# A change to a kernel

A Trainium2 kernel in raw Bass. Each change is traced through the code before it is run; then its result is given, and at the end why.

## The inputs

The reference program's inputs, by name, type and shape:

~~~text
x: float32 [16, 128, 256]
ctx_2048: float32 [16, 128, 256]
g_xattn: float32 [1]
g_ffn: float32 [1]
L0_xattn_gamma: float32 []
L0_ffn_gate_w: float32 [256, 768]
L0_ffn_up_w: float32 [256, 768]
L0_ffn_down_w: float32 [768, 256]
L0_ffn_gate_scale: float32 [768]
L0_ffn_up_scale: float32 [768]
L0_ffn_down_scale: float32 [256]
~~~

## The kernel

This version passes the check below.

~~~python
import concourse.bass as bass
from concourse import mybir
from contextlib import ExitStack
NB = 16
D = 128
L = 256
NH = 8
DH = D // NH
P = 128
LT = L // P
NPART = 3
GB = P // DH
NG = NB // GB
HH = NH // 2
NPROD = 6
RUNS = [(0, 3, 0), (3, 2, 1), (5, 1, 2)]
KS = DH * NPROD
SAVES = [(0, 0, 8), (1, 0, 4), (1, 4, 8), (2, 0, 8), (3, 0, 8)]
MAXROWS = 2
RING = 4
QUAD = 4
SLOTW = 32
I = 768
IT = I // P
HT = L // P
CH = 4
NCH = NB // CH
TOK = CH * P
EPS = 1e-5
E4M3_MIN_EXP = 2.0 ** -6
E4M3_MAGIC = 1.5 * 2.0 ** 20
def build(nc, x, ctx, g_xattn, g_ffn, gamma, gate_w, up_w, down_w, gate_scale, up_scale, down_scale, out):
    f32, f32r, bf16, f16, u32 = (mybir.dt.float32, mybir.dt.float32r, mybir.dt.bfloat16,
                                 mybir.dt.float16, mybir.dt.uint32)
    ALU = mybir.AluOpType
    ACT = mybir.ActivationFunctionType
    AX = mybir.AxisListType
    es = ExitStack()
    with es:
        def sb(name, shape, dt=f32):
            return es.enter_context(nc.sbuf_tensor(name, shape, dt))
        def sem(name):
            return es.enter_context(nc.semaphore(name))
        def sems(name, n=RING):
            return [sem(f"{name}{j}") for j in range(n)]
        parts_scr = nc.dram_tensor("parts_scr", (2, NB, DH, NPART, NH, L), bf16, kind="Internal").ap()
        u_scr = nc.dram_tensor("u_scr", (NB, QUAD, P // QUAD, 2, L), f32, kind="Internal").ap()
        r_scr = nc.dram_tensor("r_scr", (NB, 2, QUAD, L), f32, kind="Internal").ap()
        ident = sb("ident", [P, P])
        x_sb = sb("x_sb", [P, NG * NH, L])
        c_sb = sb("c_sb", [P, NG * NH, L])
        xn = sb("xn", [P, NH, L])
        rest = sb("rest", [P, HH, L])
        parts = sb("parts", [P, 2, NPART, NH, L], bf16)
        ctx_t = sb("ctx_t", [P, RING, L])
        st = sb("st", [P, RING, 2, NH, L], bf16)
        q_st, k_st = st[:, :, 0], st[:, :, 1]
        neg_max = sb("neg_max", [P, 2, QUAD * LT])
        max_t = sb("max_t", [QUAD * LT, 2, MAXROWS, P], bf16)
        p_t = sb("p_t", [P, 2, NH, LT * L])
        rest_v = p_t[:, 1, 0:2, :].rearrange("p a l -> p (a l)").rearrange("p (h l) -> p h l", h=HH)
        v_t = sb("v_t", [P, 2, LT, NH, SLOTW])
        u_sb = sb("u_sb", [P, 2, 2, L])
        s_sp = sb("s_sp", [P, GB * NH * L // P])
        r_sp = sb("r_sp", [P, GB * NH * L // P])
        u_n, r_n = c_sb[:, 0:NH, :], c_sb[:, NH:2 * NH, :]
        stats = sb("stats", [P, NB, 6])
        mv = sb("mv", [P, NB, 2])
        veps = sb("veps", [P, NB])
        rstd = sb("rstd", [P, NB])
        mhalf = sb("mhalf", [P, NB])
        gates = sb("gates", [P, 3])
        tanhs = sb("tanhs", [P, 2])
        c_att = sb("c_att", [P, 1])
        gs = sb("gs", [P, IT])
        us = sb("us", [P, IT])
        gs_half = sb("gs_half", [P, IT])
        gus = sb("gus", [P, IT])
        ds_row = sb("ds_row", [P, L])
        w_all = sb("w_all", [P, 3, HT * I])
        held = parts[:].rearrange("p m c h l -> p (m c h l)")
        x_t = held[:, 0:NCH * 2 * HT * TOK].bitcast(f16).rearrange("p (c a t n) -> p c a t n", c=NCH, a=2, t=HT)
        w_exp = held[:, held.shape[1] - 3 * 2 * HT * I:].bitcast(f32).rearrange("p (m n) -> p m n", m=3)
        w_gu = sb("w_gu", [P, 2, HT * I], f16)
        wg, wu = (w_gu[:, m].rearrange("p (t n) -> p t n", t=HT) for m in range(2))
        wd = sb("wd", [P, IT, L], f32r)
        def as_parts(ap):
            return ap.bitcast(bf16).rearrange("p (c h l) -> p c h l", c=NPART, h=HH)
        q_parts, k_parts = ([parts[:, m, :, 0:HH], parts[:, m, :, HH:NH]] for m in range(2))
        k_parts += [as_parts(w_all[:, n]) for n in range(2)]
        q_parts += [as_parts(w_all[:, 2]), as_parts(w_gu[:].rearrange("p m n -> p (m n)"))]
        xn2 = xn[:, 0:CH, :]
        th, ga, fu = (p_t[:, 0, 2 * m:2 * m + 2, :] for m in range(3))
        f_hi = sb("f_hi", [P, IT, TOK], f32r)
        f_lo = sb("f_lo", [P, IT, TOK], f32r)
        yo, o_sb = p_t[:, 1, 0:2, :], p_t[:, 1, 2:4, :]
        zeros = sb("zeros", [1, TOK], f16)
        ps = es.enter_context(nc.psum_tensor("ps", [P, 8, 512], f32))
        PS_S, PS_ST, PS_U, PS_M = 0, 4, 6, 7
        NSB, NTB = 4, 2
        PS_GU, PS_T, PS_Y = 0, 4, 6
        PS_T0 = 2
        WD = 2
        x_in = sems("x_in", 2 * NG)
        c_in = sems("c_in", 2 * NG)
        ctx_in = sems("ctx_in")
        gates_in = sem("gates_in")
        scales_in = sem("scales_in")
        w_in = sems("w_in", 3)
        consts = sem("consts")
        ones_set = sem("ones_set")
        veps_ok = sem("veps_ok")
        rstd_ok = sem("rstd_ok")
        tanh_ok = sem("tanh_ok")
        coef_ok = sem("coef_ok")
        xn_ok = sem("xn_ok")
        q_split = sem("q_split")
        q_hi = sem("q_hi")
        q_rest = sem("q_rest")
        q_last = sem("q_last")
        k_hi = sem("k_hi")
        k_rest = sem("k_rest")
        k_split = sem("k_split")
        scr_out = sems("scr_out", len(SAVES))
        q_in = sems("q_in")
        k_in = sems("k_in")
        k_first = sem("k_first")
        mx_in = [sems(f"mx_in{q}_") for q in range(2)]
        s_ok = sem("s_ok")
        max_ok = sem("max_ok")
        mt_ok = sem("mt_ok")
        mt_hi = sem("mt_hi")
        mt_split = sem("mt_split")
        st_ok = sem("st_ok")
        exp_ok = sem("exp_ok")
        vt_ok = sem("vt_ok")
        vt_sb = sem("vt_sb")
        pv_ok = sem("pv_ok")
        u_ok = sem("u_ok")
        u_out = sems("u_out")
        u_in = sems("u_in", NG)
        sum_in = sems("sum_in", NG)
        rec_ok = sem("rec_ok")
        rec_out = sems("rec_out", NG)
        rec_in = sems("rec_in", NG)
        att_ok = sem("att_ok")
        x1_ok = sem("x1_ok")
        dve = sem("dve_order")
        pool_o = sem("pool_order")
        taken = sems("taken", 2)
        w_exp_ok = sem("w_exp_ok")
        w_and = sem("w_and")
        w_sum = sem("w_sum")
        w_ok = sem("w_ok")
        v2_ok = sem("v2_ok")
        r2_ok = sem("r2_ok")
        n2_ok = sem("n2_ok")
        t_ok = sem("t_ok")
        hi_ok = sem("hi_ok")
        lo_ok = sem("lo_ok")
        gu_ok = sem("gu_ok")
        th_ok = sem("th_ok")
        fu_ok = sem("fu_ok")
        fh_ok = sem("fh_ok")
        fl_ok = sem("fl_ok")
        y_ok = sem("y_ok")
        o_ok = sem("o_ok")
        out_ok = sem("out_ok")
        n2_stats = sem("n2_stats")
        n2_aggr = sem("n2_aggr")
        ga_ok = sem("ga_ok")
        yo_ok = sem("yo_ok")
        block = es.enter_context(nc.Block())
        def load_half(eng, src, dst, done, n):
            g = n // 2
            for h in range(HH * (n % 2), HH * (n % 2 + 1)):
                eng.dma_start(dst[:, NH * g + h, :], src[GB * g:GB * (g + 1), DH * h:DH * (h + 1), :]
                              ).then_inc(done[n], 16)
        def load_stack(eng, b, s, m, done):
            for c, count, part in RUNS:
                first_part, nparts = (0, count) if m else (part, 1)
                src = parts_scr[m, bass.ds(b, 1), :, first_part:first_part + nparts].rearrange(
                    "a d c h l -> (a c) d (h l)")
                if nparts < count:
                    src = src.broadcast_to([count, DH, NH * L])
                eng.dma_start(st[DH * c:DH * (c + count), s, m].rearrange("p h l -> p (h l)"), src
                              ).then_inc(done, 16)
        STACK = 16 * len(RUNS)
        def slot_free(eng, i, k):
            if has(i, k, -1):
                eng.wait_ge(st_ok, NH * (RING * i + k))
        def saved(eng, i, k):
            if first(i):
                for n in {0: (2,), 3: (3, 4)}.get(k, ()):
                    eng.wait_ge(scr_out[n], 32)
        def has(i, k, off):
            return not isinstance(i, int) or 0 <= RING * i + k + off < NB
        def apart(eng, which):
            eng.sem_inc(taken[which], 1)
        def first(i):
            return isinstance(i, int) and i == 0
        def final(i):
            return isinstance(i, int) and i == NB // RING - 1
        def rs(i, k, off):
            return i + (k + off) // RING, (k + off) % RING
        def steps(eng, step):
            for k in range(RING):
                step(0, k)
            with eng.Fori(1, NB // RING - 1) as i:
                for k in range(RING):
                    step(i, k)
            for k in range(RING):
                step(NB // RING - 1, k)
            step(NB // RING, 0)
        @block.sync
        def _(sp):
            def load_ctx(b, slot):
                sp.dma_start(ctx_t[:, slot, :], ctx[bass.ds(b, 1)].rearrange("a p l -> (a p) l")
                             ).then_inc(ctx_in[slot], 16)
            def save(n):
                half, b0, b1 = SAVES[n]
                g, h = half // 2, HH * (half % 2)
                for m, src, done, count in ((0, q_parts[half], *((q_last, 1) if half == 3 else (q_split, half + 1))),
                                            (1, k_parts[half], k_split, half + 1)):
                    sp.wait_ge(done, count)
                    dst = parts_scr[m, GB * g + b0:GB * g + b1, :, :, h:h + HH, :].rearrange(
                        "b d c h l -> (b d) c (h l)")
                    sp.dma_start(dst, src[DH * b0:DH * b1].rearrange("p c h l -> p c (h l)")).then_inc(scr_out[n], 16)
            def load_maxima(i, k, off, quad):
                r, s = rs(i, k, off)
                sp.wait_ge(mt_split, 2 * (RING * r + s) + quad + 1)
                for part in range(MAXROWS):
                    dst = q_st[KS + part:KS + part + 1, s, QUAD * quad:QUAD * (quad + 1)]
                    sp.dma_start(dst.rearrange("p h l -> p (h l)"),
                                 max_t[:, quad, part, :]).then_inc(mx_in[quad][s], 16)
            load_half(sp, x, x_sb, x_in, 0)
            load_half(sp, ctx, c_sb, c_in, 1)
            load_half(sp, x, x_sb, x_in, 1)
            load_ctx(0, 0)
            for dst, src in ((gates[:, 0:1], g_xattn), (gates[:, 1:2], g_ffn), (gates[:, 2:3], gamma)):
                sp.dma_start(dst, src.rearrange("(a c) -> a c", c=1).broadcast_to([P, 1])).then_inc(gates_in, 16)
            load_half(sp, ctx, c_sb, c_in, 2)
            load_half(sp, x, x_sb, x_in, 2)
            save(0)
            load_half(sp, ctx, c_sb, c_in, 3)
            save(1)
            load_half(sp, x, x_sb, x_in, 3)
            for n in range(2):
                sp.wait_ge(scr_out[n], 32)
            load_stack(sp, 0, 0, 0, q_in[0])
            load_stack(sp, 0, 0, 1, k_first)
            save(2)
            for b in (1, 2):
                load_stack(sp, b, b, 0, q_in[b])
            load_ctx(1, 1)
            save(3)
            load_maxima(0, 0, 0, 0)
            load_maxima(0, 0, 0, 1)
            for b in range(2, RING):
                load_ctx(b, b)
            def load_sums(g):
                for b in range(GB * g, GB * (g + 1)):
                    sp.wait_ge(u_out[b % RING], 16 * (b // RING + 1))
                for half in range(2):
                    sp.dma_start(s_sp[64 * half:64 * (half + 1), :], u_scr[GB * g:GB * (g + 1), :, 0, half, :]
                                 ).then_inc(sum_in[g], 16)
            def load_heads(g, half):
                if half == 0:
                    if g:
                        sp.wait_ge(x1_ok, 2)
                    else:
                        sp.wait_ge(k_split, 2 * NG)
                for j in range(QUAD):
                    sp.dma_start(u_n[:, QUAD * half + j, :], u_scr[GB * g:GB * (g + 1), j, 1:1 + DH, half, :]
                                 ).then_inc(u_in[g], 16)
            def save_reciprocals(g):
                sp.wait_ge(rec_ok, g + 1)
                for half in range(2):
                    sp.dma_start(r_scr[GB * g:GB * (g + 1), half].rearrange("b j l -> b (j l)"),
                                 r_sp[64 * half:64 * (half + 1), :]).then_inc(rec_out[g], 16)
            def load_reciprocals(g):
                sp.wait_ge(rec_out[g], 32)
                src = r_scr[GB * g:GB * (g + 1)].rearrange("b f j l -> b (f j l)")
                src = src.rearrange("b (a n) -> b a n", a=1).broadcast_to([GB, DH, NH * L])
                sp.dma_start(r_n.rearrange("p h l -> p (h l)"), src).then_inc(rec_in[g], 16)
            def step(i, k):
                b = RING * i + k
                if has(i, k, 1):
                    load_maxima(i, k, 1, 0)
                if has(i, k, -1):
                    r, s = rs(i, k, -1)
                    sp.wait_ge(u_ok, b)
                    sp.dma_start(u_scr[bass.ds(b - 1, 1)].rearrange("a j r f l -> (a j r) (f l)"),
                                 u_sb[:, s % 2].rearrange("p f l -> p (f l)")).then_inc(u_out[s], 16)
                if has(i, k, 4):
                    sp.wait_ge(vt_ok, b + 1)
                    load_ctx(b + 4, k)
                if has(i, k, 3):
                    slot_free(sp, i, k)
                    load_stack(sp, b + 3, (k + 3) % RING, 0, q_in[(k + 3) % RING])
                if has(i, k, 1):
                    load_maxima(i, k, 1, 1)
                if first(i) and k == 0:
                    save(4)
                saved(sp, i, k)
                if final(i) and k == 0:
                    load_sums(0)
                    load_heads(0, 0)
                if final(i) and k == 1:
                    save_reciprocals(0)
                    load_heads(0, 1)
                    load_reciprocals(0)
            steps(sp, step)
            load_sums(1)
            load_heads(1, 0)
            save_reciprocals(1)
            load_heads(1, 1)
            load_reciprocals(1)
            def store(c, g, h):
                sp.wait_ge(o_ok, c + 1)
                for q in range(CH):
                    src = o_sb.rearrange("p a n -> p (a n)")[:, L * q:L * (q + 1)]
                    sp.dma_start(out[GB * g:GB * (g + 1), DH * (h + q):DH * (h + q + 1), :], src).then_inc(out_ok, 16)
            for c in range(NCH):
                store(c, c * CH // NH, c * CH % NH)
            sp.wait_ge(out_ok, 16 * NB)
        @block.gpsimd
        def _(pool):
            n_pool = [0]
            def link(ins):
                n_pool[0] += 1
                ins.then_inc(pool_o, 1)
                pool.wait_ge(pool_o, n_pool[0])
            load_half(pool, ctx, c_sb, c_in, 0)
            link(nc.gpsimd.memset(v_t[:].rearrange("p a t h c -> p (a t h c)"), 0.0))
            nc.gpsimd.memset(v_t[:].rearrange("p a t h c -> p (a t h) c")[:, :, 0:1], 1.0).then_inc(consts, 1)
            link(nc.gpsimd.memset(ident[:], 0.0))
            nc.gpsimd.affine_select(out=ident[:], in_=ident[:], compare_op=ALU.not_equal, fill=1.0, base=0,
                                    pattern=[[-1, P]], channel_multiplier=1).then_inc(consts, 1)
            nc.gpsimd.memset(mhalf[:], -0.5).then_inc(consts, 1)
            nc.gpsimd.memset(zeros[:], 0.0).then_inc(consts, 1)
            pool.wait_ge(consts, 4)
            def rstd_half(n):
                pool.wait_ge(veps_ok, n + 1)
                at = slice(HH * n, HH * (n + 1))
                nc.gpsimd.tensor_tensor(rstd[:, at], veps[:, at], mhalf[:, at], ALU.pow).then_inc(rstd_ok, 1)
            def heads(n):
                return slice(HH * (n % 2), HH * (n % 2 + 1))
            def flat(ap):
                return ap.rearrange("p h l -> p (h l)")
            def k_low(n):
                k, part = flat(c_sb[:, HH * n:HH * (n + 1), :]), k_parts[n]
                pool.wait_ge(k_hi, 2 * n + 1)
                pool.wait_ge(c_in[n], 16 * HH)
                if n:
                    pool.wait_ge(k_split, n)
                nc.gpsimd.tensor_tensor(flat(rest[:]), k, flat(part[:, 0]), ALU.subtract).then_inc(k_rest, 1)
                if n < 3:
                    rstd_half(n)
                pool.wait_ge(k_hi, 2 * n + 2)
                nc.gpsimd.tensor_tensor(flat(part[:, 2]), flat(rest[:]), flat(part[:, 1]),
                                        ALU.subtract).then_inc(k_split, 1)
            for n in range(2 * NG):
                k_low(n)
            for n in range(2):
                pool.wait_ge(scr_out[n], 32)
            for b in (1, 2):
                load_stack(pool, b, b, 1, k_in[b])
            rstd_half(3)
            pool.wait_ge(q_hi, 1)
            pool.wait_ge(k_split, 2 * NG)
            part = q_parts[3]
            nc.gpsimd.tensor_tensor(flat(rest[:]), flat(xn[:, heads(3), :]), flat(part[:, 0]),
                                    ALU.subtract).then_inc(q_rest, 1)
            pool.wait_ge(q_hi, 2)
            nc.gpsimd.tensor_tensor(flat(part[:, 2]), flat(rest[:]), flat(part[:, 1]),
                                    ALU.subtract).then_inc(q_last, 1)
            def rounded(m):
                raw, exp = (a[:, bass.ds(m, 1), :].rearrange("p a n -> p (a n)") for a in (w_all, w_exp))
                to = wd[:].rearrange("p t n -> p (t n)")
                if m is not WD:
                    to = w_gu[:, bass.ds(m, 1), :].rearrange("p a n -> p (a n)")
                pool.wait_ge(w_exp_ok, m + 1)
                nc.gpsimd.tensor_tensor(raw, raw, exp, ALU.add).then_inc(w_sum, 1)
                pool.wait_ge(w_sum, m + 1)
                nc.gpsimd.tensor_tensor(to, raw, exp, ALU.subtract).then_inc(w_ok, 1)
            def attention(g, n):
                pool.wait_ge(u_in[g], 128)
                pool.wait_ge(rec_in[g], 16)
                u = flat(u_n[:, heads(n), :])
                nc.gpsimd.tensor_tensor(u, u, flat(r_n[:, heads(n), :]), ALU.mult).then_inc(att_ok, 1)
            def rstd_chunk(c):
                pool.wait_ge(v2_ok, CH * (c + 1))
                nc.gpsimd.tensor_tensor(rstd[:, bass.ds(CH * c, CH)], veps[:, bass.ds(CH * c, CH)],
                                        mhalf[:, 0:CH], ALU.pow).then_inc(r2_ok, 1)
            def load_weight(m, w):
                src = w.rearrange("(t p) n -> p t n", p=P)
                pool.dma_start(w_all[:, m].rearrange("p (t n) -> p t n", t=src.shape[1]), src).then_inc(w_in[m], 16)
            def step(i, k):
                b = RING * i + k
                if has(i, k, 3):
                    slot_free(pool, i, k)
                    load_stack(pool, b + 3, (k + 3) % RING, 1, k_in[(k + 3) % RING])
                saved(pool, i, k)
                if first(i) and k == 3:
                    load_weight(0, gate_w)
                    load_weight(1, up_w)
                if final(i):
                    if k == 0:
                        load_weight(WD, down_w)
                        for dst, src in ((gs, gate_scale), (us, up_scale)):
                            pool.dma_start(dst[:], src.rearrange("(t p) -> p t", p=P),
                                           allow_slow_non_contiguous=True).then_inc(scales_in, 16)
                        pool.dma_start(ds_row[:], down_scale.rearrange("(a c) -> a c", a=1).broadcast_to([P, L])
                                       ).then_inc(scales_in, 16)
                if not isinstance(i, int) and k == 1:
                    rounded(i - 1)
                if final(i) and k == 1:
                    rounded(WD)
                if final(i) and k == 2:
                    attention(0, 0)
                    attention(0, 1)
                    rstd_chunk(0)
            steps(pool, step)
            def result(c):
                pool.wait_ge(yo_ok, c + 1)
                if not isinstance(c, int) or c > 0:
                    pool.wait_ge(out_ok, 16 * CH * c)
                x1 = x_sb[:, bass.ds(CH * c, CH), :].rearrange("p h l -> p (h l)")
                nc.gpsimd.tensor_tensor(o_sb.rearrange("p a n -> p (a n)"), yo.rearrange("p a n -> p (a n)"), x1,
                                        ALU.add).then_inc(o_ok, 1)
            def chunk(c, start, last):
                for it in range(IT):
                    n = IT * c + it
                    pool.wait_ge(fh_ok, n + 1)
                    nc.gpsimd.tensor_tensor(f_lo[:, it, :], fu[:, it % 2, :], f_hi[:, it, :].bitcast(f32),
                                            ALU.subtract).then_inc(fl_ok, 1)
                    if it == 0 and not last:
                        rstd_chunk(c + 1)
                    if it == 3 and not start:
                        result(c - 1)
                    if it >= 4 and start:
                        attention(1, it - 4)
            chunk(0, True, False)
            with pool.Fori(1, NCH - 1) as c:
                chunk(c, False, False)
            chunk(NCH - 1, False, True)
            result(NCH - 1)
        @block.scalar
        def _(act):
            for n in range(2 * NG):
                at, part = slice(HH * n, HH * (n + 1)), k_parts[n]
                act.wait_ge(c_in[n], 16 * HH)
                nc.scalar.copy(part[:, 0], c_sb[:, at, :]).then_inc(k_hi, 1)
                act.wait_ge(k_rest, n + 1)
                nc.scalar.copy(part[:, 1], rest[:]).then_inc(k_hi, 1)
            act.wait_ge(gates_in, 48)
            nc.scalar.activation(tanhs[:], gates[:, 0:2], ACT.Tanh).then_inc(tanh_ok, 1)
            def v_out(i, k, off):
                r, s = rs(i, k, off)
                b = RING * r + s
                act.wait_ge(vt_ok, b + 1)
                act.wait_ge(consts, 4)
                if has(i, k, off - 2):
                    act.wait_ge(pv_ok, b - 1)
                src = ps[:, PS_M, 0:LT * P].rearrange("p (t h d) -> p t h d", t=LT, h=NH)
                nc.scalar.copy(v_t[:, s % 2, :, :, 1:1 + DH], src).then_inc(vt_sb, 1)
            v_out(0, 0, 0)
            part = q_parts[3]
            act.wait_ge(xn_ok, NH * NG)
            nc.scalar.copy(part[:, 0], xn[:, HH:NH, :]).then_inc(q_hi, 1)
            act.wait_ge(q_rest, 1)
            nc.scalar.copy(part[:, 1], rest[:]).then_inc(q_hi, 1)
            def step(i, k):
                b = RING * i + k
                for h in range(NH):
                    if has(i, k, 0):
                        act.wait_ge(st_ok, NH * b + h + 1)
                        if h == 0 and has(i, k, -2):
                            act.wait_ge(pv_ok, b - 1)
                        nc.scalar.activation(p_t[:, k % 2, h, :], ps[:, PS_ST + h % NTB, :], ACT.Exp,
                                             scale=DH ** -0.5).then_inc(exp_ok, 1)
                    if h == 3 and has(i, k, -1):
                        r, s = rs(i, k, -1)
                        act.wait_ge(pv_ok, b)
                        if has(i, k, -3):
                            r3, s3 = rs(i, k, -3)
                            act.wait_ge(u_out[s3], 16 * (r3 + 1))
                        nc.scalar.copy(u_sb[:, s % 2].rearrange("p f l -> p (f l)"), ps[:, PS_U, :]).then_inc(u_ok, 1)
                    if h == 4 and has(i, k, 1):
                        v_out(i, k, 1)
            steps(act, step)
            def chunk_high(c, bank=PS_T):
                act.wait_ge(t_ok, c + 1)
                nc.scalar.copy(x_t[:, bass.ds(c, 1), 0].rearrange("p c t n -> p (c t) n"),
                               ps[:, bank:bank + HT, :]).then_inc(hi_ok, 1)
            def gate_tanh(n, it, start):
                act.wait_ge(gu_ok, n + 1)
                if not start:
                    act.wait_ge(ga_ok, n - 1)
                nc.scalar.activation(th[:, it % 2, :], ps[:, PS_GU + 2 * (it % 2), :], ACT.Tanh,
                                     scale=gs_half[:, it:it + 1]).then_inc(th_ok, 1)
            def fused_high(n, it):
                act.wait_ge(fu_ok, n + 1)
                nc.scalar.copy(f_hi[:, it, :], fu[:, it % 2, :]).then_inc(fh_ok, 1)
            def chunk(c, start, last):
                for it in range(IT):
                    n = IT * c + it
                    gate_tanh(n, it, start and it < 2)
                    if it > 0 or not start:
                        fused_high(n - 1, (it - 1) % IT)
                    if it == 4 and not last:
                        chunk_high(c + 1)
            chunk_high(0, PS_T0)
            act.wait_ge(coef_ok, 1)
            chunk(0, True, False)
            with act.Fori(1, NCH - 1) as c:
                chunk(c, False, False)
            chunk(NCH - 1, False, True)
            fused_high(IT * NCH - 1, IT - 1)
        @block.vector
        def _(v):
            n_dve = [0]
            def link(ins):
                n_dve[0] += 1
                ins.then_inc(dve, 1)
                v.wait_ge(dve, n_dve[0])
            def stats_half(n):
                tiles = range(HH * n, HH * (n + 1))
                v.wait_ge(x_in[n], 16 * HH)
                for t in tiles:
                    last = nc.vector.bn_stats(stats[:, t, :], x_sb[:, t, :])
                link(last)
                for t in tiles:
                    last = nc.vector.bn_aggr(mv[:, t, :], stats[:, t, :])
                link(last)
                at = slice(HH * n, HH * (n + 1))
                nc.vector.tensor_scalar(veps[:, at], mv[:, at, 1], EPS, None, ALU.add).then_inc(veps_ok, 1)
            def normalise_half(n):
                v.wait_ge(rstd_ok, n + 1)
                if n >= 2:
                    v.wait_ge(q_split, n - 1)
                for t in range(HH * n, HH * (n + 1)):
                    nc.vector.tensor_scalar(xn[:, t % NH, :], x_sb[:, t, :], mv[:, t, 0:1], rstd[:, t:t + 1],
                                            ALU.subtract, ALU.mult).then_inc(xn_ok, 1)
            def split_half(n):
                at = slice(HH * (n % 2), HH * (n % 2 + 1))
                part = q_parts[n]
                v.wait_ge(xn_ok, HH * (n + 1))
                if n:
                    v.wait_ge(q_split, n)
                link(nc.vector.tensor_copy(part[:, 0], xn[:, at, :]))
                link(nc.vector.tensor_tensor(rest_v, xn[:, at, :], part[:, 0], ALU.subtract))
                link(nc.vector.tensor_copy(part[:, 1], rest_v))
                nc.vector.tensor_tensor(part[:, 2], rest_v, part[:, 1], ALU.subtract).then_inc(q_split, 1)
            nc.vector.memset(st[KS:KS + 32, :, 1].rearrange("p s h l -> p s (h l)").bitcast(u32), 0x3F803F80
                             ).then_inc(ones_set, 1)
            stats_half(0)
            normalise_half(0)
            stats_half(1)
            split_half(0)
            normalise_half(1)
            split_half(1)
            stats_half(2)
            normalise_half(2)
            split_half(2)
            v.wait_ge(tanh_ok, 1)
            link(nc.vector.tensor_tensor(c_att[:], tanhs[:, 0:1], gates[:, 2:3], ALU.mult))
            def coefficients():
                v.wait_ge(scales_in, 48)
                nc.vector.tensor_scalar(ds_row[:], ds_row[:], tanhs[:, 1:2], None, ALU.mult)
                nc.vector.tensor_scalar(gs_half[:], gs[:], 0.5, None, ALU.mult).then_inc(coef_ok, 1)
                v.wait_ge(coef_ok, 1)
                link(nc.vector.tensor_tensor(gus[:], gs_half[:], us[:], ALU.mult))
            def reduce_max(n, before, h, quad):
                v.wait_ge(s_ok, n + 1)
                if h == 0 and before is not None:
                    v.wait_ge(mt_ok, before)
                nc.vector.tensor_reduce(neg_max[:, quad, LT * h:LT * (h + 1)],
                                        ps[:, PS_S + h, :].rearrange("p (t l) -> p t l", t=LT),
                                        axis=AX.X, op=ALU.max, negate=True).then_inc(max_ok, 1)
            def split_max(i, k, off, quad):
                r, s = rs(i, k, off)
                b = RING * r + s
                v.wait_ge(mt_ok, 2 * b + quad + 1)
                if has(i, k, off - 1):
                    r1, s1 = rs(i, k, off - 1)
                    v.wait_ge(mx_in[quad][s1], 32 * (r1 + 1))
                src = ps[0:QUAD * LT, PS_M, 0:P]
                nc.vector.tensor_copy(max_t[:, quad, 0, :], src).then_inc(mt_hi, 1)
                v.wait_ge(mt_hi, 2 * b + quad + 1)
                nc.vector.tensor_tensor(max_t[:, quad, 1, :], src, max_t[:, quad, 0, :],
                                        ALU.subtract).then_inc(mt_split, 1)
            for idx in range(8):
                reduce_max(idx, None, idx % 4, idx // 4)
                if idx == 5:
                    split_max(0, 0, 0, 0)
            stats_half(3)
            normalise_half(3)
            for idx in range(8, 12):
                reduce_max(idx, 1, idx % 4, 0)
                if idx == 9:
                    split_max(0, 0, 0, 1)
            def step(i, k):
                b = RING * i + k
                for n in range(8):
                    if has(i, k, 1 if n < 4 else 2):
                        reduce_max(8 * b + 12 + n, 2 * b + 2 + n // 4, n % 4, 1 if n < 4 else 0)
                    if n == 1 and has(i, k, 1):
                        split_max(i, k, 1, 0)
                    if n == 6 and has(i, k, 1):
                        split_max(i, k, 1, 1)
            def binades(m):
                raw, exp = (a[:, bass.ds(m, 1), :].rearrange("p a n -> p (a n)") for a in (w_all, w_exp))
                for n in (WD,) if m is WD else range(WD):
                    v.wait_ge(w_in[n], 16)
                nc.vector.tensor_scalar(exp.bitcast(u32), raw.bitcast(u32), 0x7F800000, None,
                                        ALU.bitwise_and).then_inc(w_and, 1)
                v.wait_ge(w_and, m + 1)
                nc.vector.tensor_scalar(exp, exp, E4M3_MIN_EXP, E4M3_MAGIC, ALU.max, ALU.mult).then_inc(w_exp_ok, 1)
            def reciprocals(g):
                v.wait_ge(sum_in[g], 32)
                if g:
                    v.wait_ge(rec_out[g - 1], 32)
                nc.vector.reciprocal(r_sp[:], s_sp[:]).then_inc(rec_ok, 1)
            def add_attention(g, n):
                v.wait_ge(att_ok, 2 * g + n + 1)
                at = slice(HH * n, HH * (n + 1))
                xh = x_sb[:, NH * g + HH * n:NH * g + HH * (n + 1), :].rearrange("p h l -> p (h l)")
                nc.vector.scalar_tensor_tensor(xh, u_n[:, at, :].rearrange("p h l -> p (h l)"), c_att[:, 0:1], xh,
                                               ALU.mult, ALU.add).then_inc(x1_ok, 1)
            def norm_chunk(c):
                v.wait_ge(x1_ok, c + 1)
                for q in range(CH):
                    t = CH * c + q
                    nc.vector.bn_stats(stats[:, q, :], x_sb[:, bass.ds(t, 1), :].rearrange("p a l -> p (a l)")
                                       ).then_inc(n2_stats, 1)
                for q in range(CH):
                    v.wait_ge(n2_stats, CH * c + q + 1)
                    apart(v, 1)
                    nc.vector.bn_aggr(mv[:, q, :], stats[:, q, :]).then_inc(n2_aggr, 1)
                v.wait_ge(n2_aggr, CH * c + CH)
                nc.vector.tensor_scalar(veps[:, bass.ds(CH * c, CH)], mv[:, 0:CH, 1], EPS, None,
                                        ALU.add).then_inc(v2_ok, CH)
            def norm_apply(c):
                v.wait_ge(r2_ok, c + 1)
                if not isinstance(c, int) or c > 0:
                    v.wait_ge(t_ok, c)
                for q in range(CH):
                    t = CH * c + q
                    nc.vector.tensor_scalar(xn2[:, q, :], x_sb[:, bass.ds(t, 1), :].rearrange("p a l -> p (a l)"),
                                            mv[:, q, 0:1], rstd[:, bass.ds(t, 1)],
                                            ALU.subtract, ALU.mult).then_inc(n2_ok, 1)
            def chunk_low(c, bank=PS_T):
                v.wait_ge(hi_ok, c + 1)
                hi, lo = (x_t[:, bass.ds(c, 1), part].rearrange("p c t n -> p (c t) n") for part in range(2))
                nc.vector.tensor_tensor(lo, ps[:, bank:bank + HT, :], hi, ALU.subtract).then_inc(lo_ok, 1)
            def step_v(i, k):
                if not isinstance(i, int) and k == 1:
                    binades(i - 1)
                if final(i):
                    if k == 1:
                        binades(WD)
                        coefficients()
                    if k == 2:
                        reciprocals(0)
                    if k == 3:
                        add_attention(0, 0)
                        norm_chunk(0)
                        norm_apply(0)
                        add_attention(0, 1)
                step(i, k)
            steps(v, step_v)
            chunk_low(0, PS_T0)
            def scale_out(c):
                v.wait_ge(y_ok, c + 1)
                if not isinstance(c, int) or c > 0:
                    v.wait_ge(o_ok, c)
                nc.vector.tensor_tensor(yo.rearrange("p a (b l) -> p a b l", b=2),
                                        ps[:, PS_Y:PS_Y + 2, :].rearrange("p a (b l) -> p a b l", b=2),
                                        ds_row[:].rearrange("p (a b l) -> p a b l", a=1, b=1).broadcast_to([P, 2, 2, L]),
                                        ALU.mult).then_inc(yo_ok, 1)
            def chunk(c, start, last):
                for it in range(IT):
                    n = IT * c + it
                    v.wait_ge(th_ok, n + 1)
                    nc.vector.scalar_tensor_tensor(ga[:, it % 2, :], th[:, it % 2, :], 1.0,
                                                   ps[:, PS_GU + 2 * (it % 2), :], ALU.add, ALU.mult).then_inc(ga_ok, 1)
                    v.wait_ge(ga_ok, n + 1)
                    if it >= 2 or not start:
                        v.wait_ge(fl_ok, n - 1)
                    nc.vector.scalar_tensor_tensor(fu[:, it % 2, :], ps[:, PS_GU + 2 * (it % 2) + 1, :],
                                                   gus[:, it:it + 1], ga[:, it % 2, :],
                                                   ALU.mult, ALU.mult).then_inc(fu_ok, 1)
                    if it == 0 and not last:
                        norm_chunk(c + 1)
                    if start and it == 1:
                        reciprocals(1)
                    if it == 2 and not start:
                        scale_out(c - 1)
                    if it == 3 and not last:
                        norm_apply(c + 1)
                    if it == 4 and not last:
                        chunk_low(c + 1)
                    if start and it == 5:
                        add_attention(1, 0)
                        add_attention(1, 1)
            chunk(0, True, False)
            with v.Fori(1, NCH - 1) as c:
                chunk(c, False, False)
            chunk(NCH - 1, False, True)
            scale_out(NCH - 1)
        @block.tensor
        def _(pe):
            def scores(idx, r, s, h):
                if not isinstance(idx, int) or idx >= NSB:
                    pe.wait_ge(max_ok, idx - NSB + 1)
                for t in range(LT):
                    last = nc.tensor.matmul(ps[:, PS_S + h % NSB, L * t:L * (t + 1)],
                                            q_st[0:KS, s, h, P * t:P * (t + 1)], k_st[0:KS, s, h, :],
                                            start=True, stop=True)
                last.then_inc(s_ok, 1)
            def scores_t(i, k, h):
                b = RING * i + k
                if h % QUAD == 0:
                    pe.wait_ge(mx_in[h // QUAD][k], 32 * (i + 1))
                if h >= NTB or has(i, k, -1):
                    pe.wait_ge(exp_ok, NH * b + h - NTB + 1)
                for t in range(LT):
                    last = nc.tensor.matmul(ps[:, PS_ST + h % NTB, L * t:L * (t + 1)],
                                            k_st[0:KS + MAXROWS, k, h, P * t:P * (t + 1)],
                                            q_st[0:KS + MAXROWS, k, h, :], start=True, stop=True)
                last.then_inc(st_ok, 1)
            def transpose_max(i, k, off, quad):
                r, s = rs(i, k, off)
                b = RING * r + s
                pe.wait_ge(max_ok, 8 * b + 4 * (quad + 1))
                if quad == 0:
                    if has(i, k, off - 1):
                        pe.wait_ge(mt_split, 2 * b)
                    pe.wait_ge(vt_sb, b if has(i, k, off - 1) else 1)
                else:
                    pe.wait_ge(mt_split, 2 * b + 1)
                    pe.wait_ge(vt_sb, b + 1)
                nc.tensor.transpose(ps[0:QUAD * LT, PS_M, 0:P], neg_max[:, quad, :], ident[:]).then_inc(mt_ok, 1)
            def transpose_ctx(i, k, off):
                r, s = rs(i, k, off)
                b = RING * r + s
                pe.wait_ge(ctx_in[s], 16 * (r + 1))
                if has(i, k, off - 1):
                    pe.wait_ge(mt_split, 2 * b + 1)
                for t in range(LT):
                    last = nc.tensor.transpose(ps[:, PS_M, P * t:P * (t + 1)], ctx_t[:, s, P * t:P * (t + 1)], ident[:])
                last.then_inc(vt_ok, 1)
            def weighted(i, k, off, quad, t):
                r, s = rs(i, k, off)
                b = RING * r + s
                if t == 0:
                    pe.wait_ge(exp_ok, NH * b + QUAD * (quad + 1))
                    if quad == 0:
                        pe.wait_ge(vt_sb, b + 1)
                        if has(i, k, off - 1):
                            pe.wait_ge(u_ok, b)
                for j in range(QUAD):
                    h = QUAD * quad + j
                    last = nc.tensor.matmul(ps[32 * j:32 * (j + 1), PS_U, L * quad:L * (quad + 1)],
                                            v_t[:, s % 2, t, h, :], p_t[:, s % 2, h, L * t:L * (t + 1)],
                                            start=(t == 0), stop=(t == LT - 1))
                if quad == 1 and t == LT - 1:
                    last.then_inc(pv_ok, 1)
            def transposes(c, bank=PS_T):
                pe.wait_ge(n2_ok, CH * (c + 1))
                for q in range(CH):
                    for ht in range(HT):
                        last = nc.tensor.transpose(ps[:, bank + ht, P * q:P * (q + 1)],
                                                   xn2[:, q, P * ht:P * (ht + 1)], ident[:])
                last.then_inc(t_ok, 1)
            pe.wait_ge(consts, 4)
            transpose_ctx(0, 0, 0)
            pe.wait_ge(q_in[0], STACK)
            pe.wait_ge(k_first, STACK)
            for idx in range(8):
                scores(idx, 0, 0, idx)
                if idx == 5:
                    transpose_max(0, 0, 0, 0)
            pe.wait_ge(q_in[1], STACK)
            pe.wait_ge(k_in[1], STACK)
            for idx in range(8, 12):
                scores(idx, 0, 1, idx - 8)
                if idx == 9:
                    transpose_max(0, 0, 0, 1)
            pe.wait_ge(ones_set, 1)
            def step(i, k):
                b = RING * i + k
                for h in range(NH):
                    if has(i, k, 0):
                        scores_t(i, k, h)
                    if final(i) and k == RING - 1 and h == HH:
                        pe.wait_ge(max_ok, NH * NB)
                        transposes(0, PS_T0)
                    off = 1 if h < QUAD else 2
                    if has(i, k, off):
                        r, s = rs(i, k, off)
                        if h == QUAD:
                            pe.wait_ge(q_in[s], STACK * (r + 1))
                            pe.wait_ge(k_in[s], STACK * (r if s == 0 else r + 1))
                        scores(8 * b + 12 + h, r, s, (h + QUAD) % NH)
                    if h == 0 and has(i, k, 1):
                        transpose_max(i, k, 1, 0)
                    if h in (1, 2) and has(i, k, -1):
                        weighted(i, k, -1, 1, h - 1)
                    if h == 3 and has(i, k, 1):
                        transpose_ctx(i, k, 1)
                    if h in (5, 6) and has(i, k, 0):
                        weighted(i, k, 0, 0, h - 5)
                    if h == 7 and has(i, k, 1):
                        transpose_max(i, k, 1, 1)
            steps(pe, step)
            def gate_up(c, it, start):
                n = IT * c + it
                if it == 0:
                    pe.wait_ge(lo_ok, c + 1)
                if it >= 2 or not start:
                    pe.wait_ge(fu_ok, n - 1)
                for m, w in enumerate((wg, wu)):
                    for j in range(2 * HT):
                        ht, part = j // 2, j % 2
                        last = nc.tensor.matmul(ps[:, PS_GU + 2 * (it % 2) + m, :], w[:, ht, P * it:P * (it + 1)],
                                                x_t[:, bass.ds(c, 1), part, ht, :].rearrange("p c n -> p (c n)"),
                                                start=(j == 0), stop=(j == 2 * HT - 1))
                last.then_inc(gu_ok, 1)
            def down(c, it):
                pe.wait_ge(fl_ok, IT * c + it + 1)
                if it == 0 and (not isinstance(c, int) or c > 0):
                    pe.wait_ge(yo_ok, c)
                if it == 0:
                    for n in range(CH // 2):
                        nc.tensor.matmul(ps[:, PS_Y + n, :], zeros[:, 0:P], zeros[:], start=True, stop=False)
                for q in range(CH):
                    for part, f in enumerate((f_hi, f_lo)):
                        last = nc.tensor.matmul(ps[:, PS_Y + q // 2, L * (q % 2):L * (q % 2 + 1)],
                                                f[:, it, P * q:P * (q + 1)], wd[:, it, :],
                                                start=False, stop=(it == IT - 1 and part == 1 and q % 2 == 1))
                if it == IT - 1:
                    last.then_inc(y_ok, 1)
            pe.wait_ge(u_ok, NB)
            pe.wait_ge(mt_split, 2 * NB)
            pe.wait_ge(exp_ok, NH * NB)
            pe.wait_ge(w_ok, 3)
            def chunk(c, start, last):
                for it in range(IT):
                    gate_up(c, it, start)
                    if it >= 3:
                        down(c, it - 3)
                    elif not start:
                        down(c - 1, it + 3)
                    if it == 4 and not last:
                        transposes(c + 1)
            chunk(0, True, False)
            with pe.Fori(1, NCH - 1) as c:
                chunk(c, False, False)
            chunk(NCH - 1, False, True)
            for it in range(3, IT):
                down(NCH - 1, it)
_INS = ["x", "ctx_2048", "g_xattn", "g_ffn", "L0_xattn_gamma", "L0_ffn_gate_w", "L0_ffn_up_w", "L0_ffn_down_w",
        "L0_ffn_gate_scale", "L0_ffn_up_scale", "L0_ffn_down_scale"]
def kernel(**inputs):
    import numpy as np
    import concourse.bacc as bacc
    from concourse import mybir
    from concourse.bass_utils import run_bass_kernel_spmd
    nc = bacc.Bacc("TRN2", target_bir_lowering=False, num_devices=1)
    arrays, args = {}, []
    for name in _INS:
        a = np.ascontiguousarray(inputs[name])
        if a.ndim == 0:
            a = a.reshape(1)
        arrays[f"in_{name}"] = a
        args.append(nc.dram_tensor(f"in_{name}", a.shape, mybir.dt.from_np(a.dtype), kind="ExternalInput").ap())
    shape = (NB, D, L)
    result = nc.dram_tensor("out_x", shape, mybir.dt.float32, kind="ExternalOutput").ap()
    build(nc, *args, result)
    r = run_bass_kernel_spmd(nc, [arrays], core_ids=[0])
    return r.results[0]["out_x"]
~~~

## The check

Each version is built for the chip and then run in the instruction-level simulator with its race detector on. The run must end, and the outputs must be finite and agree with the reference within bounds. A version can fail by a data race, a semaphore race, a deadlock, NaN or inf, wrong values, a read of memory that it has not written, or a refusal by the build. The simulator fills memory that was never written with NaN and refuses most reads of bytes that still belong to an earlier tile. The race detector takes semaphore waits and drains, with what follows from them, as order. Queue order serves between TensorE's matmuls and transposes, except in the row-tile case below; on another engine it does not order a compute instruction's write after an earlier compute instruction's read, whatever the distance. It also counts as data races, when nothing orders them, two engines on one PSUM bank and 32-partition quadrant, reads included; two matmuls from different row tiles of one tiling mode into one bank and quadrant; and two Pool instructions in which different Q7 cores both read or both write the same 16 partitions, the cores being counted from each operand's start partition. A wait on an engine's compute instruction covers its earlier compute instructions. Most reads of SBUF or PSUM bytes last written under another tensor's name are refused, padding included.

## Change 1, to the kernel above

~~~diff
--- before.py
+++ after.py
@@ -278,11 +278,13 @@
                 for half in range(2):
                     sp.dma_start(r_scr[GB * g:GB * (g + 1), half].rearrange("b j l -> b (j l)"),
                                  r_sp[64 * half:64 * (half + 1), :]).then_inc(rec_out[g], 16)
-            def load_reciprocals(g):
-                sp.wait_ge(rec_out[g], 32)
-                src = r_scr[GB * g:GB * (g + 1)].rearrange("b f j l -> b (f j l)")
-                src = src.rearrange("b (a n) -> b a n", a=1).broadcast_to([GB, DH, NH * L])
-                sp.dma_start(r_n.rearrange("p h l -> p (h l)"), src).then_inc(rec_in[g], 16)
+            def load_reciprocals(g, half):
+                if half == 0:
+                    sp.wait_ge(rec_out[g], 32)
+                src = r_scr[GB * g:GB * (g + 1), half].rearrange("b j l -> b (j l)")
+                src = src.rearrange("b (a n) -> b a n", a=1).broadcast_to([GB, DH, HH * L])
+                sp.dma_start(r_n[:, HH * half:HH * (half + 1), :].rearrange("p h l -> p (h l)"), src
+                             ).then_inc(rec_in[g], 16)
             def step(i, k):
                 b = RING * i + k
                 if has(i, k, 1):
@@ -308,14 +310,17 @@
                     load_heads(0, 0)
                 if final(i) and k == 1:
                     save_reciprocals(0)
+                    load_reciprocals(0, 0)
+                if final(i) and k == 2:
                     load_heads(0, 1)
-                    load_reciprocals(0)
+                    load_reciprocals(0, 1)
             steps(sp, step)
             load_sums(1)
             load_heads(1, 0)
             save_reciprocals(1)
+            load_reciprocals(1, 0)
             load_heads(1, 1)
-            load_reciprocals(1)
+            load_reciprocals(1, 1)
             def store(c, g, h):
                 sp.wait_ge(o_ok, c + 1)
                 for q in range(CH):
@@ -385,8 +390,8 @@
                 pool.wait_ge(w_sum, m + 1)
                 nc.gpsimd.tensor_tensor(to, raw, exp, ALU.subtract).then_inc(w_ok, 1)
             def attention(g, n):
-                pool.wait_ge(u_in[g], 128)
-                pool.wait_ge(rec_in[g], 16)
+                pool.wait_ge(u_in[g], 16 * HH * (n + 1))
+                pool.wait_ge(rec_in[g], 16 * (n + 1))
                 u = flat(u_n[:, heads(n), :])
                 nc.gpsimd.tensor_tensor(u, u, flat(r_n[:, heads(n), :]), ALU.mult).then_inc(att_ok, 1)
             def rstd_chunk(c):
@@ -419,8 +424,8 @@
                     rounded(WD)
                 if final(i) and k == 2:
                     attention(0, 0)
+                    rstd_chunk(0)
                     attention(0, 1)
-                    rstd_chunk(0)
             steps(pool, step)
             def result(c):
                 pool.wait_ge(yo_ok, c + 1)
@@ -439,8 +444,8 @@
                         rstd_chunk(c + 1)
                     if it == 3 and not start:
                         result(c - 1)
-                    if it >= 4 and start:
-                        attention(1, it - 4)
+                    if it in (3, 4) and start:
+                        attention(1, it - 3)
             chunk(0, True, False)
             with pool.Fori(1, NCH - 1) as c:
                 chunk(c, False, False)
@@ -465,6 +470,10 @@
                     act.wait_ge(pv_ok, b - 1)
                 src = ps[:, PS_M, 0:LT * P].rearrange("p (t h d) -> p t h d", t=LT, h=NH)
                 nc.scalar.copy(v_t[:, s % 2, :, :, 1:1 + DH], src).then_inc(vt_sb, 1)
+            def chunk_high(c, bank=PS_T):
+                act.wait_ge(t_ok, c + 1)
+                nc.scalar.copy(x_t[:, bass.ds(c, 1), 0].rearrange("p c t n -> p (c t) n"),
+                               ps[:, bank:bank + HT, :]).then_inc(hi_ok, 1)
             v_out(0, 0, 0)
             part = q_parts[3]
             act.wait_ge(xn_ok, NH * NG)
@@ -489,11 +498,9 @@
                         nc.scalar.copy(u_sb[:, s % 2].rearrange("p f l -> p (f l)"), ps[:, PS_U, :]).then_inc(u_ok, 1)
                     if h == 4 and has(i, k, 1):
                         v_out(i, k, 1)
+                    if final(i) and k == RING - 1 and h == 6:
+                        chunk_high(0, PS_T0)
             steps(act, step)
-            def chunk_high(c, bank=PS_T):
-                act.wait_ge(t_ok, c + 1)
-                nc.scalar.copy(x_t[:, bass.ds(c, 1), 0].rearrange("p c t n -> p (c t) n"),
-                               ps[:, bank:bank + HT, :]).then_inc(hi_ok, 1)
             def gate_tanh(n, it, start):
                 act.wait_ge(gu_ok, n + 1)
                 if not start:
@@ -511,7 +518,6 @@
                         fused_high(n - 1, (it - 1) % IT)
                     if it == 4 and not last:
                         chunk_high(c + 1)
-            chunk_high(0, PS_T0)
             act.wait_ge(coef_ok, 1)
             chunk(0, True, False)
             with act.Fori(1, NCH - 1) as c:
@@ -660,16 +666,16 @@
                     binades(i - 1)
                 if final(i):
                     if k == 1:
+                        reciprocals(0)
                         binades(WD)
                         coefficients()
-                    if k == 2:
-                        reciprocals(0)
                     if k == 3:
                         add_attention(0, 0)
                         norm_chunk(0)
                         norm_apply(0)
-                        add_attention(0, 1)
                 step(i, k)
+                if final(i) and k == 3:
+                    add_attention(0, 1)
             steps(v, step_v)
             chunk_low(0, PS_T0)
             def scale_out(c):
@@ -702,9 +708,8 @@
                         norm_apply(c + 1)
                     if it == 4 and not last:
                         chunk_low(c + 1)
-                    if start and it == 5:
-                        add_attention(1, 0)
-                        add_attention(1, 1)
+                    if start and it >= 4:
+                        add_attention(1, it - 4)
             chunk(0, True, False)
             with v.Fori(1, NCH - 1) as c:
                 chunk(c, False, False)
~~~

### Trace

1. Hunks, in order.
- SP `load_reciprocals(g, half)`: the one DMA into `r_n` becomes two DMAs of HH*L = 1024 columns each. `rec_in[g]` totals 32 instead of 16.
- SP steps: `load_reciprocals(0, 0)` at final k=1; `load_heads(0, 1)` and `load_reciprocals(0, 1)` at k=2. The tail for g=1 is interleaved likewise.
- Pool `attention`: waits become `u_in[g]` >= 64 or 128 and `rec_in[g]` >= 16 or 32.
- Pool: `rstd_chunk(0)` moves between the two attentions; `attention(1, 0/1)` moves to it 3 and 4.
- ACT: `chunk_high` is defined earlier, and `chunk_high(0, PS_T0)` runs at final k=3, h=6 (banks 2 and 3, `x_t`, `hi_ok`).
- DVE: `reciprocals(0)` moves to the top of k=1; `add_attention(0, 1)` follows the last `step`; `add_attention(1, 0/1)` move to it 4 and 5.

2. Shapes of the new DMAs. `r_scr[8g:8g+8, half]` is [8, 4, 256], flattened to [8, 1024], viewed as [8, 1, 1024] and broadcast to [8, 16, 1024]. The destination `r_n[:, 4*half:4*half+4, :]` is [128, 1024]. Element counts agree at 131072. The old form was [8, 16, 2048] into [128, 2048]; the form is unchanged, and a source may repeat. No refusal here.

3. Does r_scr hold the right bytes? `save_reciprocals` writes `r_scr[..., half]` for both halves, and `load_reciprocals(g, 0)` waits `rec_out[g]` >= 32, the full count of both DMAs. Half 1 follows on the same SP stream after that wait, so it needs no second one. Written before read, under the same name.

4. Is `r_n` free for the early load? `r_n` is `c_sb[:, 8:16]`, the second group of ctx. Its readers are the K splits. `load_heads(0, 0)` at k=0 waits `k_split` >= 4 on SP, before k=1, and the last split follows `k_hi` and `k_rest`. For g=1, `load_heads(1, 0)` waits `x1_ok` >= 2, which follows both `add_attention(0, *)` and so `att_ok` 1 and 2. Later `r_n` loads on SP inherit that order.

5. Counts on `u_in[0]`. `load_heads(0, 0)` issues four DMAs, +16 each: 64. `load_heads(0, 1)` issues four more on the same semaphore: 128. Pool at final k=2 runs
`pool.wait_ge(u_in[g], 16 * HH * (n + 1))`, that is 64 for n=0. Can increments of the second half meet that 64 while the first half is unfinished? It depends on whether SP holds the second half until the first has landed, or until Pool has passed its wait.

6. SP between the two halves for g=0: after the four DMAs of half 0 at k=0, the waits of step k=1 are `mt_split`, `u_ok` 13, then `rec_ok` >= 1, `rec_out[0]` >= 32; at k=2 `mt_split` and `u_ok` 14. None is `u_in[0]`. `rec_ok` 1 comes from DVE after `sum_in[0]`, which covers the `s_sp` loads only. `mt_split` at k=2 comes from DVE's `step(3, 2)`, and DVE first waits for `att_ok` at k=3. `u_ok` is ACT's, which has no wait on Pool's attention. So nothing orders `load_heads(0, 1)` after `u_in[0]` >= 64 or after Pool's wait.

7. Does SP's queue give the order instead? The Trainium skill's page on DMA states that completion is not FIFO per issuing engine, and that with two DMAs in flight on one semaphore a lower count can pass before the earlier one has landed, because later engines' increments fill it. Thus, to the race detector, the value 64 can be made of, say, 60 from half 0 and 4 from half 1. The wait then does not prove that `u_n` heads 0..3 have landed before the multiply reads them. This is a wait that different increments can meet.

8. The same for `rec_in[0]`: `load_reciprocals(0, 0)` gives 16 and `load_reciprocals(0, 1)` gives the next 16. Pool's n=0 wait is 16. SP does not wait for `rec_in` between them. The spacing of one step makes a wrong read unlikely in time, but gives no order.

9. For g=1 there is even less: `load_heads(1, 0)`, `rec_ok` >= 2, `rec_out[1]` >= 32, `load_reciprocals(1, 0)`, then at once `load_heads(1, 1)` and `load_reciprocals(1, 1)`. The two `rec_in[1]` DMAs have four head loads between them and no wait at all. `attention(1, 0)` at it=3 waits 64 and 16. Before the change the waits were 128 and 16, each the complete total, so no mixture could reach them.

10. Deadlock in the moved pieces? Pool: `attention(0, 0)` raises `att_ok` 1; DVE k=3 `add_attention(0, 0)`, `norm_chunk(0)` gives `v2_ok` 4; Pool's `rstd_chunk(0)` gives `r2_ok`; DVE `norm_apply(0)` gives `n2_ok` 4; PE at h=4 transposes and gives `t_ok` 1; ACT at h=6 reads banks 2 and 3. PE's transposes precede `scores_t` for h=6 and 7, so ACT's wait before exp 7 closes no cycle. `attention(0, 1)` then waits 128 and 32, which SP issues at k=2 without needing Pool. `reciprocals(0)` at k=1 needs `sum_in[0]`, issued at k=0 from batches 0..7. No cycle.

11. Early `chunk_high(0)`: it writes `x_t[:, 0]`, elements 0..2047 of `held`. `w_exp` starts at 12288 - 9216 = 3072, so Pool and DVE weight work does not overlap. The saves that read `parts` are complete by `scr_out` waits before the later stack loads that feed ACT's exps. `max_ok` >= 128 on PE frees banks 2 and 3 from DVE. This hunk closes.

12. DVE: `add_attention(0, 1)` touches x tiles 4..7, and `norm_chunk(0)` and `norm_apply(0)` use 0..3; `norm_chunk(1)` waits `x1_ok` >= 2. `add_attention(1, 0)` at it=4 gives `x1_ok` 3, which `norm_chunk(2)` waits for. Pool reaches `attention(1, 0)` at it=3 through `fh_ok` 4, independent of DVE's it=4. Closes.

13. Weighing: the reordering of engine work holds. The fault is the partial counts on `u_in[g]` and `rec_in[g]` while further DMAs on the same semaphore are in flight. It is met first at `attention(0, 0)`. The unordered read of `u_n` and `r_n` is a consequence; the check should name the ambiguous semaphore wait first. A semaphore race is forecast, with a pass possible only if the detector takes SP's DMAs as completing in order.

Verdict before the run: it fails with a semaphore race (chance of passing: 8 in 100).

### Result

The version failed with a semaphore race.

~~~text
SemaphoreRace: SP (I-428) increments semaphore 168:u_in0 from 64 to 80 and is not ordered after Pool (I-668)'s wait for it >= 64, which can be met by SP (I-403) (incremented it to 16), SP (I-404) (incremented it to 32), SP (I-405) (incremented it to 48), SP (I-406) (incremented it to 64) and also by SP (I-404) (incremented it to 32), SP (I-405) (incremented it to 48), SP (I-406) (incremented it to 64) and this update: on hardware the wait may pass after either.
~~~

## Trying a fix

Steps 5 to 9 found this fault. SP's I-403 to I-406, the four half-0 head loads, raise `u_in0` to 64, and a half-1 load, I-428, raises it to 80 unordered with Pool's I-668. Steps 8 and 9 carry it to `rec_in` and g=1. Each half needs its own semaphore, awaited at its complete total.

~~~diff
--- before.py
+++ after.py
@@ -139,9 +139,9 @@
         u_ok = sem("u_ok")
         u_out = sems("u_out")
-        u_in = sems("u_in", NG)
+        u_in = sems("u_in", 2 * NG)
         sum_in = sems("sum_in", NG)
         rec_ok = sem("rec_ok")
         rec_out = sems("rec_out", NG)
-        rec_in = sems("rec_in", NG)
+        rec_in = sems("rec_in", 2 * NG)
         att_ok = sem("att_ok")
         x1_ok = sem("x1_ok")
@@ -273,5 +273,5 @@
                 for j in range(QUAD):
                     sp.dma_start(u_n[:, QUAD * half + j, :], u_scr[GB * g:GB * (g + 1), j, 1:1 + DH, half, :]
-                                 ).then_inc(u_in[g], 16)
+                                 ).then_inc(u_in[2 * g + half], 16)
             def save_reciprocals(g):
                 sp.wait_ge(rec_ok, g + 1)
@@ -285,5 +285,5 @@
                 src = src.rearrange("b (a n) -> b a n", a=1).broadcast_to([GB, DH, HH * L])
                 sp.dma_start(r_n[:, HH * half:HH * (half + 1), :].rearrange("p h l -> p (h l)"), src
-                             ).then_inc(rec_in[g], 16)
+                             ).then_inc(rec_in[2 * g + half], 16)
             def step(i, k):
                 b = RING * i + k
@@ -391,6 +391,6 @@
                 nc.gpsimd.tensor_tensor(to, raw, exp, ALU.subtract).then_inc(w_ok, 1)
             def attention(g, n):
-                pool.wait_ge(u_in[g], 16 * HH * (n + 1))
-                pool.wait_ge(rec_in[g], 16 * (n + 1))
+                pool.wait_ge(u_in[2 * g + n], 16 * HH)
+                pool.wait_ge(rec_in[2 * g + n], 16)
                 u = flat(u_n[:, heads(n), :])
                 nc.gpsimd.tensor_tensor(u, u, flat(r_n[:, heads(n), :]), ALU.mult).then_inc(att_ok, 1)
~~~

Each `u_in` semaphore now receives four increments of 16 and is awaited at 64; each `rec_in` receives one and is awaited at 16. No other DMA can fill either count. The patch adds four semaphores; counting on from 168 the kernel's own stay near 208, below 256. The early `chunk_high(0)` and the moved attention steps keep their semaphore chains. The remaining risk is a race among those moves that the first message hid, which seems small. Chance of passing: 88 in 100.

The patched version passed the check.

The run confirms that the race is gone and that no second one hid behind it; the patched version was not run on a chip. The patch cures the fault: each of the four `u_in` semaphores ends at 64 and each of the four `rec_in` at 16, the counts that Pool awaits. It adds no wait and keeps the overlap of the halves, at the price of four semaphores. "Each half needs its own semaphore" was too strict: on one semaphore, a wait by SP for the first half's full count before it issues the second half's DMAs would also give order, but it would hold back that overlap. The moved Pool, ACT and DVE work passed only together, so no hunk is proven alone.

## Why change 1 failed

An increment that a wait for at least a count did not count is safe when it is ordered after the wait, or after the increments that the wait counted. The increment of I-428 is ordered after neither, so it can help to meet Pool's wait for 64. The Trainium skill's DMA page adds that completion is not FIFO per issuing engine, and asks for one semaphore per in-flight slot. Before the change, waits of 128 and 16, each the complete total, protected these lines.

A chip could be harmed: the multiply in `attention(0, 0)` could read a head of `r_n` that had not landed. The DMA page records stale reads of this kind on trn2; for this kernel it is not run.

The trace in hindsight. The forecast was right, and by the right cause; steps 5 to 7 decided it.

Step 11 is false in "It writes `x_t[:, 0]`, elements 0..2047": the copy writes `x_t[:, bass.ds(c, 1), 0]`, one part of 2*512, so 0..1023. Its conclusion stands, since `w_exp` starts at 3072.

Step 10 is too broad in "without needing Pool": SP's `mt_split` waits at k=2 are for batch 15, whose K stack Pool loads at k=0. That load comes before Pool's attention in its stream, so there is still no cycle.

The partial counts on `rec_in[0]` and for g=1, in steps 8 and 9, hold by the code but are not named by the message; the patched version removes both. Its pass also bears out the conclusions of steps 10 to 12 on the moved work, in the simulator. Step 8's "unlikely in time" was a guess.

To carry over. When one complete wait on a DMA semaphore is split into partial counts, check whether the later DMAs' increments are ordered after that partial wait, or after the increments that it counts. If they are ordered after neither, the partial count can be met by the wrong DMAs, even when they are issued later from the same engine.
